# A change to a kernel

A Trainium2 kernel in raw Bass. Each change is traced through the code before it is run; then its result is given, and at the end why.

## The inputs

From the reference program:

~~~python
kernel_name = 'mk_metaformer_d1_conv_nchw256_r2_3c3033'
~~~

The reference program's inputs, by name, type and shape:

~~~text
x: float32 [1, 128, 40, 40]
L0_conv_w_qkv: float32 [384, 128]
L0_conv_b_qkv: float32 [384]
L0_conv_w_proj: float32 [128, 128]
L0_conv_b_proj: float32 [128]
L0_ffn_router_w: float32 [8, 128]
L0_ffn_w1: float32 [8, 128, 128]
L0_ffn_b1: float32 [8, 128]
L0_ffn_w2: float32 [8, 128, 128]
L0_ffn_b2: float32 [8, 128]
~~~

## The kernel

This version passes the check below. Parts that the changes do not touch are left out, as marked.

~~~python
from contextlib import ExitStack
import numpy as np
import concourse.bass as bass
from concourse import mybir
F32 = mybir.dt.float32
I32 = mybir.dt.int32
ALU = mybir.AluOpType
ACT = mybir.ActivationFunctionType
AX = mybir.AxisListType.X
C = 128
HEADS = 8
HC = C // HEADS
SZ = 40
L = SZ * SZ
K = 17
PAD = K // 2
K2 = K * K
PS = SZ + 2 * PAD
IMG = 3168
IMGP = PS + IMG
SLAB = (PS + 1) * K
NU = 9
FRONT, REAR = C - 1 - K, C - 1
GAP = REAR + FRONT
ZBUF = GAP + C * SLAB
NZK, NZV = 4, 4
SKEW = 1079
BIG = 1e30
Q = 400
NQ = L // Q
NB = 3
NC3 = 3 * C + K
KTW = NU * C + K
GW = 26
YP = SZ + 2 * 8 - 1
KH = SZ + 8
BOFF = 135
BW = 334
TKW = 216
NCC = HC - 1
GIMG = (SZ - 1) * PS + SZ + NCC
TW = 32
NTW = C // TW
TS = TW // HC
NPS = TS + 1
PW, PL = 34, 8
PN = PL + PW * SZ + 4
NR = 23
E8 = 8
TT = 100
NT = L // TT
def lanes():
    s = C - 1 - np.arange(C)
    co = 97 * s % C
    assert ((K2 * co) % C == s).all()
    return s, co, K2 * co // C
# ... lines 57 to 80 left out
    hot = (hs[:, None] == np.arange(8)[None]) & (r[:, None] != 0)
# ... lines 82 to 92 left out
    off, at, parts = 0, {}, []
    for n, a in t.items():
        a = np.asarray(a, np.float32).reshape(C, -1)
        at[n] = (off, a.shape[1])
        off += a.shape[1]
        parts.append(a)
    return at, np.ascontiguousarray(np.concatenate(parts, 1))
CAT, CTAB = consts()
def touched_tile(u, i):
    top = 8 * u + TS * i + NPS - 2
    ys = [y for y in range(SZ) if 8 * u + TS * i - GW <= y + y // HC <= top]
    return (ys[0], ys[-1] + 1) if ys else None
def blocks(x, t):
    pos = []
    for k in range(4 * t, 4 * t + 4):
        for h in range(8):
            if 0 <= k - h < SZ:
                pos += [K * k - h + x, K * k - h + x + HC - 1]
    return [d for d in (0, 1) if min(pos) // C <= t // 2 + d <= max(pos) // C]
def turns(x):
    olds = [x - 2, x - 1] if x >= 2 else [x - 1]
    if len(olds) == 2 and olds[0] // K == olds[1] // K:
        return [("turn2", olds[0] % K, olds[0] // K)]
    return [("turn1", o % K, o // K) for o in olds]
def program(nc, x_in, wq_t, wqr_t, wk_t, wv_t, wp_t, bq_rot, bq_s, bkv, bproj, rw_t, w1, b1_t, w2, b2, ctab, out):
    with ExitStack() as ctx:
        def sb(name, cols, dt=F32):
            return ctx.enter_context(nc.sbuf_tensor(name, [C, cols], dt))
        def sem(name):
            return ctx.enter_context(nc.semaphore(name))
        def dram(name, n):
            return nc.dram_tensor(name, [n], F32, kind="Internal")
        def v(t, off, *dims, parts=C, p0=0):
            pitch = t[:].ap[0][0]
            return bass.AP(t[:].tensor, t[:].offset + p0 * pitch + off, [[pitch, parts]] + [list(d) for d in dims])
        def dv(t, off, *dims):
            return bass.AP(t[:].tensor, off, [list(d) for d in dims])
        con = sb("con", CTAB.shape[1])
        def cv(name, *dims, off=0, parts=C):
            o, n = CAT[name]
            return v(con, o + off, *(dims or [(1, n)]), parts=parts)
        kimg, vimg = sb("kimg", IMGP), sb("vimg", IMGP)
        xt, xln = sb("xt", L), sb("xln", L)
        qrot, sbd, ebd = sb("qrot", SZ * YP), sb("sbd", SZ * YP), sb("ebd", L)
        wide = sb("wide", 2 * L)
        frot = wide[:, 0:L]
        tok = frot
        lg = wide[:, L:2 * L]
        qy = ebd
        den, rt = sb("den", SZ * NB), sb("rt", SZ * NB)
        uv = [sb(f"uv{i}", SLAB) for i in range(2)]
        sk = [sb(f"sk{i}", NU * C) for i in range(2)]
        zt = sb("zt", 3 * NU * C)
        slabs = sb("slabs", 2 * NU * C + 2 * KTW + 4 * 8 * KH + 2 * 8 * KH)
        sv = [slabs[:, i * NU * C:(i + 1) * NU * C] for i in range(2)]
        a0 = 2 * NU * C
        kt = [slabs[:, a0 + i * KTW:a0 + (i + 1) * KTW] for i in range(2)]
        a0 += 2 * KTW
        wb = [slabs[:, a0 + i * 8 * KH:a0 + (i + 1) * 8 * KH] for i in range(4)]
        a0 += 4 * 8 * KH
        inj = [slabs[:, a0 + i * 8 * KH:a0 + (i + 1) * 8 * KH] for i in range(2)]
        scn, exb = sb("scn", 2 * NB * NC3), sb("exb", 2 * NB * NC3)
        ex = [exb[:, i * NB * NC3:(i + 1) * NB * NC3] for i in range(2)]
        lowest = sb("lowest", 2 * NB)
        pm = [sb(f"pm{i}", PN) for i in range(2)]
        mx = [sb(f"mx{i}", 4 * SZ) for i in range(2)]
        hotp = [sb(f"hotp{i}", 8 * SZ) for i in range(2)]
        osel = sb("osel", NPS * SZ)
        pr = [sb(f"pr{i}", L) for i in range(2)]
        wq2, wqr, wk, wv, wp = sb("wq2", 2 * C), sb("wqr", C), sb("wk", C), sb("wv", C), sb("wp", C)
        qspread = [sv, kt]
        prod = [pr[0], pr[1], ebd, pr[1]]
        gk, gk_own = wide, scn
        gv, gv_own = zt, kimg
        rexp = zt
        bqr, bqs, bk2, bp = sb("bqr", SZ), sb("bqs", HC), sb("bk2", 2), sb("bp", 1)
        rw, b1s, b2s = sb("rw", E8), sb("b1s", E8), sb("b2s", C)
        w1s, w2s = sk
        mean_w = sb("mean_w", C)
        epst = sb("epst", 2)
        stat = sb("stat", 2 * NT)
        hb = [v((kimg, vimg)[e // 4], e % 4 * Q, (1, Q)) for e in range(E8)]
        hw = [v(scn, i * Q, (1, Q)) for i in range(2)]
        combt = sbd
        ps = ctx.enter_context(nc.psum_tensor("ps", [C, 8 * 512], F32))
        def bank(b, *dims, off=0, parts=C, p0=0):
            return v(ps, 512 * b + off, *dims, parts=parts, p0=p0)
        kimd, vimd = dram("kimd", (C + 2 * HC) * IMGP), dram("vimd", (C + 2 * HC) * IMGP)
        zsl = dram("zsl", (NZK + NZV) * ZBUF + GAP)
        frd = dram("frd", 2 * C * L)
        combd = dram("combd", E8 * L)
        names = """x_in w_q w_kv w_late consts const_set zero_img zero_buf gaps_in
            mean_ready centred sq_ready var_ready std_ready rstd_ready rstd_spread normed
            k_ready v_ready k_copied v_copied qt_ready qt_copied q_spread
            bq_scaled qy_ready qy_copied qr_ready qr_copied
            kim_out kim_in vim_out vim_in gk_ready gv_ready
            zslab zt_ready zt_copied
            pq_ready kprod kpair kacc sb_copied
            slab_copied w_ready inj_ready kt_half kt_turned scores_done shifted exps pt_done mask_ready masked
            hot eb_red av_done o_used fd_ready
            eb_perm vprod vacc rot_out nat_in zsum rden rexp_ready r_nat att_nat proj_done
            resid logit_ready route comb_ready comb_t comb_copied
            h_ready comb_out c_ready gelu_done weighted y_done y_evac y_sum out_sent""".split()
        S = {n: sem(n) for n in names}
        zstored = [sem(f"zstored{i}") for i in range(2)]
        zskewed = [sem(f"zskewed{i}") for i in range(2)]
        stored = [sem(f"stored{i}") for i in range(2)]
        skewv = [sem(f"skewv{i}") for i in range(2)]
        weights_in = [sem(f"weights_in{k}") for k in range(1, NQ)]
        block = ctx.enter_context(nc.Block())
        ZORDER = (1, 2, 3, 0)
        RROWS = ((0, 16, 0), (9, 32, 16), (25, 40, 39))
        ROT = []
        for y in range(SZ):
            if not ROT or K * y // C != K * ROT[-1][0] // C:
                ROT.append([y, y])
            ROT[-1][1] = y + 1
        def zt_bank(n, g):
            return (4, 4, 0, 3)[n] + g if n < 3 else (3, 0, 1)[g]
        def zrow(b):
            return b * ZBUF + GAP
        def store_slab(eng, b, src, done):
            eng.dma_start(dv(zsl, zrow(b), (SLAB, C), (1, SLAB)), src[:]).then_inc(done, 16)
        def load_skewed(eng, b, dst, off, done):
            eng.dma_start(v(dst, off, (1, SKEW)),
                          dv(zsl, zrow(b) - FRONT, (SLAB + 1, C), (1, SKEW))).then_inc(done, 16)
        def images_out(eng, img, d, done):
            eng.dma_start(dv(d, 0, (IMGP, C), (1, IMGP)), img[:]).then_inc(done, 16)
            eng.dma_start(dv(d, C * IMGP, (IMGP, 2 * HC), (1, IMGP)), v(img, 0, (1, IMGP), parts=2 * HC)).then_inc(done, 16)
        def images_in(eng, d, before, own, done):
            n = 8 * NCC
            eng.dma_start(v(before, 0, (1, GIMG), parts=n),
                          dv(d, (2 * HC + 1) * IMGP + 17 * PS + K + 1 - HC, (IMGP + 1, NCC), (HC * IMGP, 8), (1, GIMG))
                          ).then_inc(done, 16)
            eng.dma_start(v(own, 0, (1, GIMG), parts=n),
                          dv(d, K + 1 - HC, (IMGP + 1, NCC), (HC * IMGP, 8), (1, GIMG))).then_inc(done, 16)
        def live(cc):
            return 8 * (NCC - cc)
        def weight_slab(j, e):
            return v(slabs, 2 * Q * e + Q * j, (1, Q))
        def weight_last(e):
            return v((qrot, ebd)[e // 4], e % 4 * Q, (1, Q))
        def lgv(i, *dims):
            return v(lg, i * NT * 8, *(dims or [(8, NT), (1, 8)]), parts=TT)
        mm = nc.tensor.matmul
        NROUTE = 26
        @block.sync
        def _(sp):
            sp.wait_ge(S["const_set"], 4)
            for k in range(NQ):
                sp.dma_start(xt[:, k * Q:(k + 1) * Q], x_in[:, k * Q:(k + 1) * Q]).then_inc(S["x_in"], 16)
            sp.dma_start(wk[:], wk_t).then_inc(S["w_kv"], 16)
            sp.dma_start(wv[:], wv_t).then_inc(S["w_kv"], 16)
            sp.dma_start(bk2[:], bkv).then_inc(S["w_kv"], 16)
            sp.dma_start(bp[:], bproj).then_inc(S["w_late"], 16)
            sp.dma_start(wp[:], wp_t).then_inc(S["w_late"], 16)
            sp.dma_start(rw[:], rw_t).then_inc(S["w_late"], 16)
            sp.dma_start(b1s[:], b1_t).then_inc(S["w_late"], 16)
            sp.dma_start(b2s[0:E8, :], b2).then_inc(S["w_late"], 16)
            sp.wait_ge(S["zero_buf"], 1)
            n = NZK + NZV + 1
# ... lines 254 to 256 left out
            def zk_store(n):
                sp.wait_ge(S["zslab"], n + 1)
                store_slab(sp, ZORDER[n], uv[n & 1], zstored[n & 1])
            def zk_load(n):
                sp.wait_ge(zstored[n & 1], 16 * (n // 2 + 1))
                if n >= 2:
                    sp.wait_ge(S["zt_ready"], 3 * (n - 1))
                load_skewed(sp, ZORDER[n], sk[n & 1], K * ZORDER[n], zskewed[n & 1])
            sp.wait_ge(S["zero_buf"], 4)
            sp.wait_ge(S["gaps_in"], 16)
            sp.wait_ge(S["kim_out"], 32)
            sp.wait_ge(S["normed"], NQ)
            images_in(sp, kimd, gk, gk_own, S["kim_in"])
            zk_store(0)
            zk_store(1)
            zk_load(0)
            zk_load(1)
            zk_store(2)
            zk_store(3)
            zk_load(2)
            zk_load(3)
            sp.wait_ge(S["v_copied"], NQ)
            images_out(sp, vimg, vimd, S["vim_out"])
            def store(x):
                sp.wait_ge(S["slab_copied"], x + 1)
                if x >= NZV:
                    sp.wait_ge(skewv[x & 1], 16 * ((x - NZV) // 2 + 1))
                store_slab(sp, NZK + x % NZV, uv[x & 1], stored[x & 1])
            def load(x):
                sp.wait_ge(stored[x & 1], 16 * (x // 2 + 1))
                if x < 2:
                    sp.wait_ge(S["pq_ready"], NQ * NCC)
                else:
                    sp.wait_ge(S["av_done"], x - 1)
                load_skewed(sp, NZK + x % NZV, sv[x & 1], 0, skewv[x & 1])
            store(0)
            store(1)
            load(0)
            load(1)
            for i in range(SZ):
                if i + 2 < SZ:
                    store(i + 2)
                if i == 0:
                    sp.wait_ge(S["zt_ready"], 3 * NZK)
                    sp.dma_start(v(w1s, 0, (C, E8), (1, C)), w1.rearrange("e d f -> d e f")).then_inc(S["w_late"], 16)
                    sp.dma_start(v(w2s, 0, (C, E8), (1, C)), w2.rearrange("e d f -> d e f")).then_inc(S["w_late"], 16)
                if 2 <= i:
                    load(i)
                if i == SZ - 3:
                    sp.wait_ge(S["kt_turned"], 36)
                    sp.wait_ge(S["vim_out"], 32)
                    sp.wait_ge(S["kim_out"], 32)
                    images_in(sp, vimd, gv, gv_own, S["vim_in"])
            sp.wait_ge(S["fd_ready"], SZ)
            for i in range(2):
                sp.dma_start(dv(frd, i * C * L, (L, C), (1, L)), frot[:]).then_inc(S["rot_out"], 16)
            sp.wait_ge(S["rot_out"], 32)
            sp.wait_ge(S["inj_ready"], SZ)
            for y0, y1 in ROT:
                r0 = K * y0 % C
                sp.dma_start(v(sbd, y0 * SZ, (SZ, y1 - y0), (1, SZ)),
                             dv(frd, r0 * L + y0 * SZ, (L, C), (K * L + SZ, y1 - y0), (1, SZ))
                             ).then_inc(S["nat_in"], 16)
# ... lines 320 to 333 left out
        def _(pool):
            gp = nc.gpsimd
            gp.memset(pm[0][:], 0.0).then_inc(S["zero_buf"], 1)
            gp.memset(kimg[:], 0.0).then_inc(S["zero_img"], 1)
            gp.memset(vimg[:], 0.0).then_inc(S["zero_img"], 1)
            pool.wait_ge(S["x_in"], 16 * NQ)
            pool.dma_start(con[:], ctab).then_inc(S["consts"], 16)
            gp.memset(pm[1][:], 0.0).then_inc(S["zero_buf"], 1)
            for i in range(2):
                gp.memset(sk[i][:], 0.0).then_inc(S["zero_buf"], 1)
            for i in range(2):
                gp.memset(v(sv[i], SKEW, (1, NU * C - SKEW)), 0.0).then_inc(S["zero_buf"], 1)
                gp.memset(v(kt[i], NU * C, (1, K)), 0.0).then_inc(S["zero_buf"], 1)
            gp.memset(qrot[:], 0.0).then_inc(S["zero_buf"], 1)
            gp.memset(sbd[:], 0.0).then_inc(S["zero_buf"], 1)
            def spread(x):
                if x >= 2:
                    pool.wait_ge(S["scores_done"], NB * (x - 1))
                for d in range(2):
                    gp.tensor_tensor(v(wb[2 * (x & 1) + d], 0, (64, 6), (8, 8), (1, 8)),
                                     cv("band", (8, 6), (K, 8), (1, 8), off=BOFF - 7 + x - C * d),
                                     v(qrot, x * YP, (8, 6), (1, 8), (1, 8)), ALU.mult).then_inc(S["w_ready"], 1)
            def boundary(x):
                gp.tensor_tensor(v(inj[x & 1], 0, (8, KH), (1, 8)), cv("hot_rev", (0, KH), (1, 8)),
                                 v(sbd, x * YP, (1, KH), (1, 8)), ALU.mult).then_inc(S["inj_ready"], 1)
            def mask(x):
                if x >= 2:
                    pool.wait_ge(S["masked"], x - 1)
                gp.tensor_tensor(v(mx[x & 1], 0, (SZ, 4), (1, SZ)), cv("rm", (SZ, 4), (1, SZ)),
                                 cv("cm", (SZ, 4), (0, SZ), off=x), ALU.mult).then_inc(S["mask_ready"], 1)
            def pick(x):
                pool.wait_ge(S["masked"], x + 1)
                if x >= 2:
                    pool.wait_ge(S["eb_red"], x - 1)
                gp.tensor_tensor(v(hotp[x & 1], 0, (8 * HC, 2), (8, HC), (1, 8)),
                                 v(pm[x & 1], PL, (HC * PW + 1, 2), (PW, HC), (1, 8)),
                                 cv("hot", (0, 2), (0, HC), (1, 8)), ALU.mult)
                gp.tensor_tensor(v(hotp[x & 1], 16 * HC, (8, 8), (1, 8)),
                                 v(pm[x & 1], PL + 2 * (HC * PW + 1), (PW, 8), (1, 8)),
                                 cv("hot", (0, 8), (1, 8)), ALU.mult).then_inc(S["hot"], 1)
            pool.wait_ge(S["consts"], 16)
            pool.wait_ge(S["qr_copied"], NQ)
            spread(0)
            spread(1)
            mask(0)
            mask(1)
            pool.wait_ge(S["sb_copied"], NQ)
            boundary(0)
            boundary(1)
            for i in range(SZ + 2):
                if 2 <= i + 1 < SZ:
                    spread(i + 1)
# ... lines 386 to 390 left out
                if i == SZ - 1:
                    pool.wait_ge(S["vim_in"], 32)
                    gp.tensor_tensor(v(gv, 0, (1, GIMG), parts=8 * NCC), v(gv, 0, (1, GIMG), parts=8 * NCC),
                                     v(gv_own, 0, (1, GIMG), parts=8 * NCC), ALU.subtract).then_inc(S["gv_ready"], 1)
            for k in range(NQ):
                pool.wait_ge(S["y_evac"], k + 1)
                gp.tensor_tensor(xln[:, k * Q:(k + 1) * Q], xln[:, k * Q:(k + 1) * Q],
                                 tok[:, k * Q:(k + 1) * Q], ALU.add).then_inc(S["y_sum"], 1)
        def norm_scalar(act, n0, src, dst, eps):
            for k in range(NQ):
                act.wait_ge(S["centred"], n0 + k + 1)
                nc.scalar.activation(dst[:, k * Q:(k + 1) * Q], src[:, k * Q:(k + 1) * Q], ACT.Square
                                     ).then_inc(S["sq_ready"], 1)
            act.wait_ge(S["var_ready"], n0 // NQ + 1)
            nc.scalar.activation(v(stat, 0, (1, NT), parts=TT), bank(0, (1, NT), parts=TT), ACT.Sqrt,
                                 bias=epst[0:TT, eps:eps + 1]).then_inc(S["std_ready"], 1)
        @block.scalar
        def _(act):
# ... lines 409 to 416 left out
            act.wait_ge(S["w_kv"], 48)
            def image(dst, b, ready, copied):
                act.wait_ge(S["zero_img"], b + 1)
                for k in range(NQ):
                    act.wait_ge(S[ready], k + 1)
                    nc.scalar.activation(v(dst, (PAD + 1 + 10 * k) * PS + PAD, (PS, 10), (1, SZ)),
                                         bank(k, (SZ, 10), (1, SZ)), ACT.Identity,
                                         bias=bk2[:, b:b + 1]).then_inc(S[copied], 1)
            def slab_of(img, x, dst):
                return nc.scalar.activation(v(dst, 0, (K, PS + 1), (1, K)), v(img, x, (PS, PS + 1), (1, K)), ACT.Copy)
            def zslab(n):
                act.wait_ge(S["k_copied"], NQ)
                if n >= 2:
                    act.wait_ge(zstored[n & 1], 16 * (n // 2))
                slab_of(kimg, K * ZORDER[n], uv[n & 1]).then_inc(S["zslab"], 1)
            def slab(x):
                if x < 2:
                    act.wait_ge(zstored[x & 1], 32)
                else:
                    act.wait_ge(stored[x & 1], 16 * (x // 2))
                slab_of(vimg, x, uv[x & 1]).then_inc(S["slab_copied"], 1)
            image(kimg, 0, "k_ready", "k_copied")
            zslab(0)
# ... lines 440 to 447 left out
            def zt_copy(n):
                for g in range(3):
                    act.wait_ge(S["zt_ready"], 3 * n + g + 1)
                    w = (4, 4, 1)[g] * C
                    if ZORDER[n]:
                        dst = [v(zt, (ZORDER[n] - 1) * NU * C + 4 * g * C, (1, w))]
                    else:
                        dst = [v(kt[i], 4 * g * C, (1, w)) for i in range(2)]
                    for d in dst:
                        last = nc.scalar.activation(d, bank(zt_bank(n, g), (1, w)), ACT.Copy)
                    last.then_inc(S["zt_copied"], 1)
# ... lines 459 to 481 left out
            def exps(x):
                if x >= 2:
                    act.wait_ge(S["pt_done"], x - 1)
                for g in range(NB):
                    act.wait_ge(S["shifted"], NB * x + g + 1)
                    a = g * NC3
                    nc.scalar.activation(v(ex[x & 1], a, (1, NC3)), v(scn, (x & 1) * NB * NC3 + a, (1, NC3)), ACT.Exp,
                                         scale=-1.0, bias=lowest[:, NB * (x & 1) + g:NB * (x & 1) + g + 1],
                                         accum_out=den[:, NB * x + g:NB * x + g + 1]).then_inc(S["exps"], 1)
# ... lines 491 to 498 left out
            def gelu(k, e, at):
                t = E8 * k + e
                act.wait_ge(S["h_ready"], t + 1)
                if at:
                    act.wait_ge(S["weighted"], t - (E8 - 1))
                nc.scalar.activation(hb[e], bank(e & 3 if at else e % 3, (1, Q)), ACT.Gelu, bias=b1s[:, e:e + 1]
                                     ).then_inc(S["gelu_done"], 1)
# ... lines 506 to 536 left out
        def _(pe):
# ... lines 538 to 540 left out
            for k in range(NQ):
                pe.wait_ge(S["normed"], k + 1)
                mm(bank(k, (1, Q)), wk[:], xln[:, k * Q:(k + 1) * Q], start=True, stop=True).then_inc(S["k_ready"], 1)
            pe.wait_ge(S["w_q"], 80)
            for t in range(NT):
# ... lines 546 to 549 left out
            for k in range(NQ):
                pe.wait_ge(S["k_copied"], k + 1)
                mm(bank(k, (1, Q)), wv[:], xln[:, k * Q:(k + 1) * Q], start=True, stop=True).then_inc(S["v_ready"], 1)
            for k in range(NQ):
                pe.wait_ge(S["qt_copied"], k + 1)
# ... lines 555 to 566 left out
            def zturn(n):
                pe.wait_ge(zskewed[n & 1], 16 * (n // 2 + 1))
                for g in range(3):
                    if n == 0:
                        pe.wait_ge(S["qy_copied"], NQ)
                    elif n == 1:
                        pe.wait_ge(S["zt_copied"], 3)
                    elif n == 2:
                        pe.wait_ge(S["kprod"], NQ * NCC)
                    else:
                        pe.wait_ge(S["zt_copied"], (6, 7, 8)[g])
                    for i in range((4, 4, 1)[g]):
                        last = nc.tensor.transpose(bank(zt_bank(n, g), (1, C), off=i * C),
                                                   v(sk[n & 1], (4 * g + i) * C, (1, C)), cv("ident", (1, C)))
                    last.then_inc(S["zt_ready"], 1)
            for cc in range(NCC + 3):
                for k in range(NQ):
                    if cc < NCC:
                        if cc == 0:
                            pe.wait_ge(S["qr_copied"], k + 1)
                        else:
                            pe.wait_ge(S["kprod"], NQ * (cc - 1) + k + 1)
# ... lines 589 to 597 left out
                if cc >= 2:
                    pair = cc // 2 - 1
                    pe.wait_ge(S["kpair"], pair + 1)
                    if pair == 0:
                        pe.wait_ge(S["zt_copied"], 6)
                    n = live(2 * pair)
                    for k in (0, 1) if cc % 2 == 0 else (2, 3):
                        last = mm(bank(4 + k, (1, Q)), cv("unperm", (1, C), parts=n),
                                  v(prod[2 * pair & 3], k * Q, (1, Q), parts=n),
                                  start=(pair == 0), stop=(2 * pair == NCC - 1), skip_group_check=True)
                    if cc & 1:
                        last.then_inc(S["kacc"], 1)
            def scores(x):
                for g in range(NB):
                    if g == 0:
                        if x == 0:
                            pe.wait_ge(S["zt_copied"], 3 * NZK)
                        else:
                            pe.wait_ge(S["kt_turned"], x)
                        pe.wait_ge(S["w_ready"], 2 * x + 2)
                        pe.wait_ge(S["inj_ready"], x + 1)
                    if x >= 1:
                        pe.wait_ge(S["shifted"], NB * (x - 1) + g + 1)
                    need = {i: blocks(x, NTW * g + i) for i in range(NTW)}
                    def score(i, n):
                        t = NTW * g + i
                        d = need[i][n]
                        mm(bank(g, (1, NC3), parts=TW, p0=TW * i), v(wb[2 * (x & 1) + d], t * TW, (1, TW)),
                           v(kt[x & 1], (t // 2 + d) * C, (1, NC3)), start=(n == 0), stop=False, skip_group_check=True)
                    def join(i):
                        t = NTW * g + i
                        return mm(bank(g, (1, C), parts=TW, p0=TW * i), v(inj[x & 1], t * TW, (1, TW)),
                                  cv("ident", (1, C)), start=False, stop=True, skip_group_check=True)
                    for i in range(NTW):
                        score(i, 0)
                    twice = [i for i in range(NTW) if len(need[i]) == 2]
                    for i in twice:
                        score(i, 1)
                    for i in [i for i in range(NTW) if i not in twice] + twice:
                        last = join(i)
                    last.then_inc(S["scores_done"], 1)
            def turn_probs(x):
                if x >= 1:
                    pe.wait_ge(S["masked"], x)
                for g in range(NB):
                    pe.wait_ge(S["exps"], NB * x + g + 1)
                    for lw in range(3):
                        nc.tensor.transpose(bank(3 + lw, (8, HC), (7, 8), off=C * g + 7),
                                            v(ex[x & 1], g * NC3 + lw * C, (1, C)), cv("ident", (1, C)))
                    last = mm(bank(7, (2, HC), (1, 2), off=2 * HC * g + 1, parts=K),
                              v(ex[x & 1], g * NC3 + 3 * C, (1, K)), cv("ident", (8, HC), (1, 2), off=6),
                              start=True, stop=True, skip_group_check=True)
                last.then_inc(S["pt_done"], 1)
            def products(x):
                pe.wait_ge(S["masked"], x + 1)
                pe.wait_ge(skewv[x & 1], 16 * (x // 2 + 1))
                if x >= 1:
                    pe.wait_ge(S["o_used"], x)
                parts = [(u, i, *touched_tile(u, i)) for u in range(NU) for i in range(NTW) if touched_tile(u, i)]
                for u, i, a, z in parts:
                    at0 = PL + PW * a + 8 * u + TS * i - 1 - a
                    final = not any(q[0] > u and q[1] == i for q in parts)
                    last = mm(bank(6, (1, NPS * (z - a)), off=NPS * a, parts=TW, p0=TW * i),
                              v(sv[x & 1], u * C + TW * i, (1, TW)),
                              v(pm[x & 1], at0, (PW - 1, z - a), (1, NPS)),
                              start=(u == 0), stop=final, skip_group_check=True)
                last.then_inc(S["av_done"], 1)
            pe.wait_ge(S["sb_copied"], NQ)
            zturn(2)
            zturn(3)
            for i in range(SZ + 2):
# ... lines 669 to 672 left out
                if 0 <= i - 2 < SZ:
                    products(i - 2)
            pe.wait_ge(S["shifted"], NB * SZ)
            pe.wait_ge(S["masked"], SZ)
            pe.wait_ge(S["o_used"], SZ)
            for k in range(NQ):
                pe.wait_ge(S["eb_red"], SZ)
                mm(bank(k, (1, Q)), cv("perm"), ebd[:, k * Q:(k + 1) * Q], start=True, stop=True
                   ).then_inc(S["eb_perm"], 1)
# ... lines 682 to 689 left out
            pe.wait_ge(S["vprod"], NQ * NCC)
            pe.wait_ge(S["rexp_ready"], NB)
            for k in range(NQ):
                first = True
# ... lines 694 to 701 left out
                last.then_inc(S["r_nat"], 1)
            pe.wait_ge(S["w_late"], 16 * 7)
            for k in range(NQ):
                pe.wait_ge(S["att_nat"], k + 1)
                mm(bank(k, (1, Q)), wp[:], frot[:, k * Q:(k + 1) * Q], start=True, stop=True
                   ).then_inc(S["proj_done"], 1)
            def logits():
                for t in range(NT):
                    last = mm(bank(3, (1, 8), off=8 * t, parts=TT), tok[:, t * TT:(t + 1) * TT], rw[:],
                              start=True, stop=True, skip_group_check=True)
                last.then_inc(S["logit_ready"], 1)
            norm_tensor(pe, NQ, xt, lambda k: [(S["resid"], k + 1)], logits)
            pe.wait_ge(S["normed"], NQ + 1)
            def up(k, e, at):
                t = E8 * k + e
                if at:
                    pe.wait_ge(S["gelu_done"], t - 3)
                elif e >= 3:
                    pe.wait_ge(S["gelu_done"], e - 2)
                mm(bank(e & 3 if at else e % 3, (1, Q)), v(w1s, e * C, (1, C)), v(xln, k * Q, (1, Q)),
                   start=True, stop=True).then_inc(S["h_ready"], 1)
            def spread(e):
                if e >= 2:
                    pe.wait_ge(S["weighted"], e - 1)
                for i in range(4):
                    last = nc.tensor.transpose(bank(2 + (e & 1), (1, TT), off=TT * i),
                                               v(lg, E8 * i + e, (0, C), parts=TT),
                                               cv("ident", (1, TT), parts=TT))
                last.then_inc(S["c_ready"], 1)
            def down(k, e, at):
                t = E8 * k + e
                if e == 0:
                    if at:
                        pe.wait_ge(S["y_evac"], k)
                    mm(bank(4, (1, Q)), b2s[:], v(combt, k * Q, (1, Q)),
                       start=True, stop=False, skip_group_check=True).then_inc(S["y_done"], 1)
                pe.wait_ge(S["weighted"], t + 1)
                mm(bank(4, (1, Q)), v(w2s, e * C, (1, C)), hw[e & 1], start=False, stop=(e == E8 - 1),
                   skip_group_check=True).then_inc(S["y_done"], 1)
# ... lines 741 to 763 left out
            def chunk(k, last):
                for e in range(E8):
                    if e < E8 - 2:
                        up(k, e + 2, 1)
                    elif not last:
                        up(k + 1, e - (E8 - 2), 1)
                    down(k, e, 1)
# ... lines 771 to 773 left out
        def normalise(dve, n0, k, cen, dst):
            c = slice(k * Q, (k + 1) * Q)
            dve.wait_ge(S["rstd_spread"], n0 + k + 1)
            nc.vector.tensor_tensor(dst[:, c], cen[:, c], bank(4 + k, (1, Q)), ALU.mult).then_inc(S["normed"], 1)
        def norm_vector(dve, n0, src, cen, dst, chunks):
            for k in range(NQ):
                c = slice(k * Q, (k + 1) * Q)
                dve.wait_ge(S["mean_ready"], n0 + k + 1)
                nc.vector.tensor_tensor(cen[:, c], src[:, c], bank(k, (1, Q)), ALU.subtract).then_inc(S["centred"], 1)
            dve.wait_ge(S["std_ready"], n0 // NQ + 1)
            nc.vector.reciprocal(v(stat, NT, (1, NT), parts=TT), v(stat, 0, (1, NT), parts=TT)).then_inc(S["rstd_ready"], 1)
            for k in range(chunks):
                normalise(dve, n0, k, cen, dst)
        @block.vector
        def _(dve):
# ... lines 789 to 813 left out
            for cc in range(NCC):
                n = live(cc)
                if cc >= 4 and cc % 2 == 0:
                    dve.wait_ge(S["kacc"], cc // 2 - 1)
                if cc >= 3 and cc % 2:
                    dve.wait_ge(S["kpair"], cc // 2)
                for k in range(NQ):
                    dve.wait_ge(S["pq_ready"], NQ * cc + k + 1)
                    nc.vector.scalar_tensor_tensor(v(prod[cc & 3], k * Q, (SZ, 10), (1, SZ), parts=n),
                                                   bank(k, (SZ, 10), (1, SZ), parts=n), bqs[0:n, cc:cc + 1],
                                                   v(gk, cc + 10 * k * PS, (PS, 10), (1, SZ), parts=n),
                                                   ALU.add, ALU.mult).then_inc(S["kprod"], 1)
                if cc & 1:
                    a, b = prod[cc & 2], prod[(cc & 2) + 1]
# ... lines 828 to 830 left out
                elif cc == NCC - 1:
                    dve.wait_ge(S["kprod"], NQ * NCC)
                    nc.vector.memset(rt[:], 0.0).then_inc(S["kpair"], 1)
            halves = [0]
            def turn(x):
                dve.wait_ge(S["zt_copied"], 3 * NZK)
                if x >= 2:
                    dve.wait_ge(S["scores_done"], NB * (x - 1))
                todo = turns(x)
                for n, (name, ph, a) in enumerate(todo):
                    if n:
                        last.then_inc(S["kt_half"], 1)
                        halves[0] += 1
                        dve.wait_ge(S["kt_half"], halves[0])
                    last = nc.vector.copy_predicated(v(kt[x & 1], 0, (C, NU), (1, C)),
                                                     cv(name, (9, NU), (1, C), off=(1 - C - ph) % K).bitcast(I32),
                                                     v(zt, a * NU * C, (C, NU), (1, C)))
                last.then_inc(S["kt_turned"], 1)
            def shift(x, g):
                dve.wait_ge(S["scores_done"], NB * x + g + 1)
                if x >= 2:
                    dve.wait_ge(S["exps"], NB * (x - 2) + g + 1)
                i = NB * (x & 1) + g
                nc.vector.tensor_tensor_reduce(v(scn, i * NC3, (1, NC3)), bank(g, (1, NC3)), cv("pos"), 1.0, 3e38,
                                               ALU.add, ALU.min, lowest[:, i:i + 1]).then_inc(S["shifted"], 1)
            def weigh(x):
                dve.wait_ge(S["pt_done"], x + 1)
                dve.wait_ge(S["mask_ready"], x + 1)
                if x >= 2:
                    dve.wait_ge(S["av_done"], x - 1)
                    dve.wait_ge(S["hot"], x - 1)
                p_, m_ = pm[x & 1], mx[x & 1]
                for a, n in ((0, HC), (1, HC), (2, 8)):
                    tt(v(p_, PL + a * (HC * PW + 1), (PW, n), (8, 3), (1, 8)),
                       bank(3, (8, n), (512, 3), (1, 8), off=56 + 8 * HC * a),
                       v(m_, HC * a, (1, n), (SZ, 3), (0, 8)), ALU.mult)
                tt(v(p_, PL + 24, (HC * PW + 1, 2), (PW, HC), (1, 2), parts=K),
                   bank(7, (2 * HC, 2), (2, HC), (1, 2), off=2, parts=K),
                   v(m_, 3 * SZ, (HC, 2), (1, HC), (0, 2), parts=K), ALU.mult)
                tt(v(p_, PL + 24 + 2 * (HC * PW + 1), (PW, 8), (1, 2), parts=K),
                   bank(7, (2, 8), (1, 2), off=2 + 4 * HC, parts=K),
                   v(m_, 3 * SZ + 2 * HC, (1, 8), (0, 2), parts=K), ALU.mult).then_inc(S["masked"], 1)
            def pick_out(x):
                dve.wait_ge(S["av_done"], x + 1)
                if x >= 1:
                    dve.wait_ge(S["fd_ready"], x)
                tt(osel[:], bank(6, (1, NPS * SZ)), cv("slot_o"), ALU.mult).then_inc(S["o_used"], 1)
            def boundary_probs(x):
                dve.wait_ge(S["hot"], x + 1)
                nc.vector.tensor_reduce(v(ebd, x, (SZ, SZ)), v(hotp[x & 1], 0, (8, SZ), (1, 8)), AX, ALU.add
                                        ).then_inc(S["eb_red"], 1)
            def pick_sum(x):
                dve.wait_ge(S["o_used"], x + 1)
                nc.vector.tensor_reduce(v(frot, x, (SZ, SZ)), v(osel, 0, (NPS, SZ), (1, NPS)), AX, ALU.add
                                        ).then_inc(S["fd_ready"], 1)
            dve.wait_ge(S["consts"], 16)
            dve.wait_ge(S["kacc"], HC // 2)
            turn(1)
            for i in range(SZ + 3):
                if 0 <= i - 3 < SZ:
                    pick_out(i - 3)
                    boundary_probs(i - 3)
                    pick_sum(i - 3)
                if 2 <= i + 1 < SZ:
                    turn(i + 1)
                if i < SZ:
                    for g in range(NB):
                        shift(i, g)
                if 0 <= i - 1 < SZ:
                    weigh(i - 1)
            dve.wait_ge(S["exps"], NB * SZ)
            nc.vector.reciprocal(rt[:], den[:]).then_inc(S["rden"], 1)
            dve.wait_ge(S["gv_ready"], 1)
            for cc in range(NCC):
                n = live(cc)
                if cc >= 2:
                    dve.wait_ge(S["vacc"], cc - 1)
                for k in range(NQ):
                    dve.wait_ge(S["eb_perm"], k + 1)
                    tt(v(pr[cc & 1], k * Q, (SZ, 10), (1, SZ), parts=n), bank(k, (SZ, 10), (1, SZ), parts=n),
                       v(gv, cc + 10 * k * PS, (PS, 10), (1, SZ), parts=n), ALU.mult).then_inc(S["vprod"], 1)
            dve.wait_ge(S["rden"], 1)
            dve.wait_ge(S["vprod"], NQ * NCC)
            for g, (a, z, o) in enumerate(RROWS):
                tt(v(rexp, SZ * o, (SZ, z - a), (1, SZ)), v(rt, g, (0, z - a), (NB, SZ)),
                   cv("row_of", (1, z - a), (0, SZ), off=a - (HC * g - 7)), ALU.mult).then_inc(S["rexp_ready"], 1)
            dve.wait_ge(S["nat_in"], 16 * len(ROT))
            dve.wait_ge(S["vacc"], NCC)
            for k in range(NQ):
                c = slice(k * Q, (k + 1) * Q)
                tt(sbd[:, c], sbd[:, c], bank(4 + k, (1, Q)), ALU.add).then_inc(S["zsum"], 1)
            for k in range(NQ):
                c = slice(k * Q, (k + 1) * Q)
                dve.wait_ge(S["zsum"], k + 1)
                dve.wait_ge(S["r_nat"], k + 1)
                tt(frot[:, c], sbd[:, c], bank(k, (1, Q)), ALU.mult).then_inc(S["att_nat"], 1)
            for k in range(NQ):
                c = slice(k * Q, (k + 1) * Q)
# ... lines 929 to 933 left out
            count = [0]
            def link(ins, last=False, chunk=None):
                count[0] += 1
                ins.then_inc(S["route"], 1)
                if chunk is not None:
                    normalise(dve, NQ, chunk, tok, xln)
                if not last:
                    dve.wait_ge(S["route"], count[0])
            col = lambda i, bc=False: v(lg, 11 * NT * 8 + i * NT, (1, NT), *([(0, 8)] if bc else []), parts=TT)
            iota = cv("iota", (0, NT), (1, 8), parts=TT)
# ... lines 944 to 971 left out
            def weighted(k, e, at, weight):
                t = E8 * k + e
                dve.wait_ge(S["gelu_done"], t + 1)
                if at == 0:
                    dve.wait_ge(S["c_ready"], t + 1)
                if e >= 2:
                    dve.wait_ge(S["y_done"], (E8 + 1) * k + e)
                elif at:
                    dve.wait_ge(S["y_done"], (E8 + 1) * k + e - 1)
                tt(hw[e & 1], hb[e], weight, ALU.mult
                   ).then_inc(S["weighted"], 1)
            def finish(k):
                dve.wait_ge(S["y_done"], (E8 + 1) * k + E8 + 1)
                tt(v(tok, k * Q, (1, Q)), v(xt, k * Q, (1, Q)), bank(4, (1, Q)), ALU.add).then_inc(S["y_evac"], 1)
# ... lines 986 to 997 left out
def kernel(x, L0_conv_w_qkv, L0_conv_b_qkv, L0_conv_w_proj, L0_conv_b_proj,
# ... lines 999 to 1022 left out
    args = [nc.dram_tensor(n, list(a.shape), F32, kind="ExternalInput").ap() for n, a in arrays.items()]
    out = nc.dram_tensor("out", [C, L], F32, kind="ExternalOutput").ap()
# ... lines 1025 to 1028 left out
~~~

## The check

Each version is built for the chip and then run in the instruction-level simulator with its race detector on. The run must end, and the outputs must be finite and agree with the reference within bounds. A version can fail by a data race, a semaphore race, a deadlock, NaN or inf, wrong values, a read of memory that it has not written, or a refusal by the build. The simulator fills memory that was never written with NaN and refuses most reads of bytes that still belong to an earlier tile.

## Change 1, to the kernel above

~~~diff
--- before.py
+++ after.py
@@ -34,9 +34,11 @@
 GW = 26
 YP = SZ + 2 * 8 - 1
 KH = SZ + 8
-BOFF = 135
-BW = 334
+BOFF = 80
+BW = 208
+HB = C // 2
 TKW = 216
+NSPLIT = 4
 NCC = HC - 1
 GIMG = (SZ - 1) * PS + SZ + NCC
 TW = 32
@@ -102,13 +104,18 @@
     top = 8 * u + TS * i + NPS - 2
     ys = [y for y in range(SZ) if 8 * u + TS * i - GW <= y + y // HC <= top]
     return (ys[0], ys[-1] + 1) if ys else None
-def blocks(x, t):
-    pos = []
-    for k in range(4 * t, 4 * t + 4):
-        for h in range(8):
-            if 0 <= k - h < SZ:
-                pos += [K * k - h + x, K * k - h + x + HC - 1]
-    return [d for d in (0, 1) if min(pos) // C <= t // 2 + d <= max(pos) // C]
+def halves_of(x):
+    full, split = [], []
+    for t in range(NB * NTW):
+        pos = [K * k - h + x + e for k in range(4 * t, 4 * t + 4) for h in range(8) if 0 <= k - h < SZ for e in (0, HC - 1)]
+        if min(pos) >= HB * (t + 1):
+            full.append(1)
+        else:
+            full.append(0)
+            if max(pos) >= HB * (t + 2):
+                split.append(t)
+    assert full == sorted(full) and all(b - a == 1 for a, b in zip(split, split[1:])) and len(split) <= NSPLIT
+    return full, split
 def turns(x):
     olds = [x - 2, x - 1] if x >= 2 else [x - 1]
     if len(olds) == 2 and olds[0] // K == olds[1] // K:
@@ -148,7 +155,8 @@
         a0 = 2 * NU * C
         kt = [slabs[:, a0 + i * KTW:a0 + (i + 1) * KTW] for i in range(2)]
         a0 += 2 * KTW
-        wb = [slabs[:, a0 + i * 8 * KH:a0 + (i + 1) * 8 * KH] for i in range(4)]
+        wb = [slabs[:, a0 + i * 8 * KH:a0 + (i + 1) * 8 * KH] for i in range(2)]
+        wsplit = [slabs[:, a0 + (i + 2) * 8 * KH:a0 + (i + 3) * 8 * KH] for i in range(2)]
         a0 += 4 * 8 * KH
         inj = [slabs[:, a0 + i * 8 * KH:a0 + (i + 1) * 8 * KH] for i in range(2)]
         scn, exb = sb("scn", 2 * NB * NC3), sb("exb", 2 * NB * NC3)
@@ -158,7 +166,9 @@
         mx = [sb(f"mx{i}", 4 * SZ) for i in range(2)]
         hotp = [sb(f"hotp{i}", 8 * SZ) for i in range(2)]
         osel = sb("osel", NPS * SZ)
-        pr = [sb(f"pr{i}", L) for i in range(2)]
+        prb = sb("prb", 2 * L)
+        pr = [prb[:, i * L:(i + 1) * L] for i in range(2)]
+        kh = [prb[:, i * KTW:(i + 1) * KTW] for i in range(2)]
         wq2, wqr, wk, wv, wp = sb("wq2", 2 * C), sb("wqr", C), sb("wk", C), sb("wv", C), sb("wp", C)
         qspread = [sv, kt]
         prod = [pr[0], pr[1], ebd, pr[1]]
@@ -189,7 +199,7 @@
             zslab zt_ready zt_copied
             pq_ready kprod kpair kacc sb_copied
             slab_copied w_ready inj_ready kt_half kt_turned scores_done shifted exps pt_done mask_ready masked
-            hot eb_red av_done o_used fd_ready
+            kh_zero hot eb_red av_done o_used fd_ready
             eb_perm vprod vacc rot_out nat_in zsum rden rexp_ready r_nat att_nat proj_done
             resid logit_ready route comb_ready comb_t comb_copied
             h_ready comb_out c_ready gelu_done weighted y_done y_evac y_sum out_sent""".split()
@@ -198,6 +208,7 @@
         zskewed = [sem(f"zskewed{i}") for i in range(2)]
         stored = [sem(f"stored{i}") for i in range(2)]
         skewv = [sem(f"skewv{i}") for i in range(2)]
+        kh_in = [sem(f"kh_in{i}") for i in range(2)]
         weights_in = [sem(f"weights_in{k}") for k in range(1, NQ)]
         block = ctx.enter_context(nc.Block())
         ZORDER = (1, 2, 3, 0)
@@ -234,6 +245,12 @@
             return v((qrot, ebd)[e // 4], e % 4 * Q, (1, Q))
         def lgv(i, *dims):
             return v(lg, i * NT * 8, *(dims or [(8, NT), (1, 8)]), parts=TT)
+        def bands_until(x):
+            n = 0
+            for i in range(x + 1):
+                full, split = halves_of(i)
+                n += 1 + (1 in full) + bool(split)
+            return n
         mm = nc.tensor.matmul
         NROUTE = 26
         @block.sync
@@ -289,13 +306,26 @@
                 else:
                     sp.wait_ge(S["av_done"], x - 1)
                 load_skewed(sp, NZK + x % NZV, sv[x & 1], 0, skewv[x & 1])
+            def half_blocks(x):
+                if x == 0:
+                    sp.wait_ge(S["zt_copied"], 3 * NZK)
+                    sp.wait_ge(S["kacc"], HC // 2)
+                else:
+                    sp.wait_ge(S["kt_turned"], x)
+                a, b = kh[x & 1], kt[x & 1]
+                sp.dma_start(v(a, 0, (1, KTW), parts=HB), v(b, 0, (1, KTW), parts=HB, p0=HB)).then_inc(kh_in[x & 1], 16)
+                sp.dma_start(v(a, 0, (1, KTW - C), parts=HB, p0=HB), v(b, C, (1, KTW - C), parts=HB)
+                             ).then_inc(kh_in[x & 1], 16)
             store(0)
             store(1)
             load(0)
             load(1)
+            half_blocks(0)
+            half_blocks(1)
             for i in range(SZ):
                 if i + 2 < SZ:
                     store(i + 2)
+                    half_blocks(i + 2)
                 if i == 0:
                     sp.wait_ge(S["zt_ready"], 3 * NZK)
                     sp.dma_start(v(w1s, 0, (C, E8), (1, C)), w1.rearrange("e d f -> d e f")).then_inc(S["w_late"], 16)
@@ -346,13 +376,20 @@
                 gp.memset(v(kt[i], NU * C, (1, K)), 0.0).then_inc(S["zero_buf"], 1)
             gp.memset(qrot[:], 0.0).then_inc(S["zero_buf"], 1)
             gp.memset(sbd[:], 0.0).then_inc(S["zero_buf"], 1)
+            def band(x, dst, a, z, n):
+                gp.tensor_tensor(v(dst, 0, (TW, z - a), (8, 4), (1, 8)),
+                                 cv("band", (4, z - a), (K, 4), (1, 8), off=BOFF - 7 + x + 4 * a - HB * n),
+                                 v(qrot, x * YP + 4 * a, (4, z - a), (1, 4), (1, 8)), ALU.mult).then_inc(S["w_ready"], 1)
             def spread(x):
                 if x >= 2:
                     pool.wait_ge(S["scores_done"], NB * (x - 1))
-                for d in range(2):
-                    gp.tensor_tensor(v(wb[2 * (x & 1) + d], 0, (64, 6), (8, 8), (1, 8)),
-                                     cv("band", (8, 6), (K, 8), (1, 8), off=BOFF - 7 + x - C * d),
-                                     v(qrot, x * YP, (8, 6), (1, 8), (1, 8)), ALU.mult).then_inc(S["w_ready"], 1)
+                full, split = halves_of(x)
+                z = full.count(0)
+                band(x, wb[x & 1], 0, z, 0)
+                if z < NB * NTW:
+                    band(x, v(wb[x & 1], TW * z, (1, TW)), z, NB * NTW, 1)
+                if split:
+                    band(x, wsplit[x & 1], split[0], split[-1] + 1, 2)
             def boundary(x):
                 gp.tensor_tensor(v(inj[x & 1], 0, (8, KH), (1, 8)), cv("hot_rev", (0, KH), (1, 8)),
                                  v(sbd, x * YP, (1, KH), (1, 8)), ALU.mult).then_inc(S["inj_ready"], 1)
@@ -608,31 +645,32 @@
                     if cc & 1:
                         last.then_inc(S["kacc"], 1)
             def scores(x):
+                full, split = halves_of(x)
                 for g in range(NB):
                     if g == 0:
                         if x == 0:
                             pe.wait_ge(S["zt_copied"], 3 * NZK)
                         else:
                             pe.wait_ge(S["kt_turned"], x)
-                        pe.wait_ge(S["w_ready"], 2 * x + 2)
+                        pe.wait_ge(kh_in[x & 1], 32 * (x // 2 + 1))
+                        pe.wait_ge(S["kh_zero"], 2)
+                        pe.wait_ge(S["w_ready"], bands_until(x))
                         pe.wait_ge(S["inj_ready"], x + 1)
                     if x >= 1:
                         pe.wait_ge(S["shifted"], NB * (x - 1) + g + 1)
-                    need = {i: blocks(x, NTW * g + i) for i in range(NTW)}
-                    def score(i, n):
-                        t = NTW * g + i
-                        d = need[i][n]
-                        mm(bank(g, (1, NC3), parts=TW, p0=TW * i), v(wb[2 * (x & 1) + d], t * TW, (1, TW)),
-                           v(kt[x & 1], (t // 2 + d) * C, (1, NC3)), start=(n == 0), stop=False, skip_group_check=True)
+                    def score(i, n, w, first):
+                        b = NTW * g + i + n
+                        mm(bank(g, (1, NC3), parts=TW, p0=TW * i), w, v((kt, kh)[b & 1][x & 1], b // 2 * C, (1, NC3)),
+                           start=first, stop=False, skip_group_check=True)
                     def join(i):
                         t = NTW * g + i
                         return mm(bank(g, (1, C), parts=TW, p0=TW * i), v(inj[x & 1], t * TW, (1, TW)),
                                   cv("ident", (1, C)), start=False, stop=True, skip_group_check=True)
                     for i in range(NTW):
-                        score(i, 0)
-                    twice = [i for i in range(NTW) if len(need[i]) == 2]
+                        score(i, full[NTW * g + i], v(wb[x & 1], (NTW * g + i) * TW, (1, TW)), True)
+                    twice = [t - NTW * g for t in split if t // NTW == g]
                     for i in twice:
-                        score(i, 1)
+                        score(i, 2, v(wsplit[x & 1], (NTW * g + i - split[0]) * TW, (1, TW)), False)
                     for i in [i for i in range(NTW) if i not in twice] + twice:
                         last = join(i)
                     last.then_inc(S["scores_done"], 1)
@@ -644,6 +682,7 @@
                     for lw in range(3):
                         nc.tensor.transpose(bank(3 + lw, (8, HC), (7, 8), off=C * g + 7),
                                             v(ex[x & 1], g * NC3 + lw * C, (1, C)), cv("ident", (1, C)))
+                for g in range(NB):
                     last = mm(bank(7, (2, HC), (1, 2), off=2 * HC * g + 1, parts=K),
                               v(ex[x & 1], g * NC3 + 3 * C, (1, K)), cv("ident", (8, HC), (1, 2), off=6),
                               start=True, stop=True, skip_group_check=True)
@@ -885,17 +924,20 @@
                                         ).then_inc(S["fd_ready"], 1)
             dve.wait_ge(S["consts"], 16)
             dve.wait_ge(S["kacc"], HC // 2)
+            for i in range(2):
+                nc.vector.memset(v(kh[i], KTW - C, (1, C)), 0.0).then_inc(S["kh_zero"], 1)
+            dve.wait_ge(S["kh_zero"], 2)
             turn(1)
             for i in range(SZ + 3):
                 if 0 <= i - 3 < SZ:
                     pick_out(i - 3)
                     boundary_probs(i - 3)
                     pick_sum(i - 3)
-                if 2 <= i + 1 < SZ:
-                    turn(i + 1)
                 if i < SZ:
                     for g in range(NB):
                         shift(i, g)
+                if i + 2 < SZ:
+                    turn(i + 2)
                 if 0 <= i - 1 < SZ:
                     weigh(i - 1)
             dve.wait_ge(S["exps"], NB * SZ)
~~~

### Trace

1. The diff, hunk by hunk.
- Constants: BOFF 80, BW 208, new HB = 64, NSPLIT = 4.
- `blocks` is replaced by `halves_of`, which returns a flag per tile and a list of split tiles.
- The four `wb` views become two `wb` and two `wsplit` over the same `slabs` columns.
- `pr` becomes two slices of `prb` (3200 columns); `kh` is two views of KTW columns over the same `prb`.
- New semaphores `kh_zero`, `kh_in0`, `kh_in1`; new helper `bands_until`.
- SP gains `half_blocks`, two SBUF-to-SBUF DMAs per row from `kt` to `kh`.
- Pool: `spread` now issues one to three `band` instructions.
- PE: `scores` uses 64-row block starts, reading `kt` or `kh`, with waits on `kh_in`, `kh_zero` and a new `w_ready` count.
- PE: `turn_probs` has its bank 7 matmuls in a loop of their own.
- DVE: two memsets of the `kh` tails, a wait on `kh_zero`, and `turn(i + 2)` placed after `shift(i)`.

2. Shapes. KTW = 9*128 + 17 = 1169. `kh[0]` is `prb` columns 0 to 1168, `kh[1]` 1169 to 2337, inside 3200. `wsplit` needs at most 4*32 = 128 columns of the 384 in its view. Space use is unchanged but for the constant table, which shrinks.

3. Band indices. The start is 73 + x + 4a - 64n, with steps 4, 17 and 1. For n = 0, x = 39: a tile is full when 68t - 7 + 39 >= 64(t+1), so t >= 8 and z = 8. The last index is 73 + 39 + 28 + 51 + 7 = 198, below 208. For n = 1, x = 39 the last is 9 + 39 + 44 + 58 = 150. For n = 2 a split tile needs about 4t + x >= 62, so the start is at least 7. The accesses fit. The contents of the band table are left out with `consts`, so its values cannot be checked here.

4. Waits on `w_ready`. `bands_until(x)` sums 1 + (1 in full) + bool(split) for rows 0 to x. `spread` issues one band for n = 0, one if z < 12, and one if split is non-empty. The counts agree. z cannot be 0, since tile 0 has a minimum near x - 7, far below 64.

5. Old readers of `prb`. Do the memsets and DMAs overwrite `prod` values still needed? `kacc` rises once per odd cc from 3 to 17, so it reaches 8 after the last pair; both `half_blocks(0)` and the memsets wait for 8 (`HC // 2`). The PE is then done with `prod`, and DVE has issued its last pair addition before the `rt` memset that raised `kpair`. The later `pr` writes in the value products follow `eb_perm`, behind all the scores. That is closed by `dve.wait_ge(S["eb_perm"], k + 1)`.

6. Two writers of `kh[0]`. DVE:
`nc.vector.memset(v(kh[i], KTW - C, (1, C)), 0.0).then_inc(S["kh_zero"], 1)`.
`v` has parts = C by default, so the memset covers partitions 0 to 127, columns 1041 to 1168.
SP, first DMA:
`sp.dma_start(v(a, 0, (1, KTW), parts=HB), v(b, 0, (1, KTW), parts=HB, p0=HB))`.
This covers partitions 0 to 63, columns 0 to 1168. The overlap is partitions 0 to 63, columns 1041 to 1168. Only the second DMA, with KTW - C columns on partitions 64 to 127, stays clear of the memset.

Is there an order between them for x = 0? SP waits for `zt_copied` 12 and `kacc` 8. `zt_copied` is raised by ACT and `kacc` by PE; neither follows the memset. The memset itself comes after `dve.wait_ge(S["kacc"], HC // 2)`, the same event that releases SP. `kh_zero` is waited for by DVE and by PE, never by SP. In the other direction, DVE before the memset waits for nothing that follows the DMA. So both are released by `kacc` = 8 and write the same bytes with no edge between them.

Could an earlier SP wait supply the edge? `load(0)` and `load(1)` wait for `stored` and `pq_ready`, which are met without the memset. `store(0)` and `store(1)` wait on ACT's `slab_copied`. None requires `kh_zero`. The Trainium skill's big-picture page says engines run in parallel and synchronise only through semaphores, so no implicit order exists.

7. Does PE's wait for both events repair it? PE waits for `kh_in` 32 and `kh_zero` 2 before reading, so reads follow both writes. The order of the two writes stays free, and a late memset would replace copied values by zero. The finding is a write-write race on `kh[0]`, present in the wait graph whatever the timing.

8. The other parity. For x = 1, `half_blocks(1)` waits for `kt_turned` 1. `turn(1)` comes after `dve.wait_ge(S["kh_zero"], 2)`, so the memset of `kh[1]` precedes that DMA. For x = 2 the wait on `kt_turned` 2 also stands behind it. Only row 0 is exposed.

9. Reuse in the middle, x = 20. `turn(20)` waits for `scores_done` 3*19 = 57, which is scores(18) finished, the last reader of `kh[0]` and `kt[0]`. `half_blocks(20)` waits for `kt_turned` 20, so the overwrite of `kh[0]` is ordered. `turn(22)` waits for 63, after scores(20), which waited for `kh_in[0]` at 32*11; so the DMA's read of `kt[0]` is over. `kh_in` has separate semaphores per parity and each pair must reach its full 32, as the skill's DMA page requires for completion.

10. Deadlock. SP at trip i stands at `half_blocks(i + 2)` until `turn(i + 2)`, which follows shift(i), hence scores(i), whose DMA was issued at trip i - 2. DVE before it needs products(i - 3), whose load was issued at trip i - 3. No cycle shows. At the end, i = 37 runs `half_blocks(39)` and `turn(39)`, which raises `kt_turned` to 39. The PE loop body is partly left out.

11. `turn_probs`: the bank 7 matmuls come after all `exps` waits, and `pt_done` is still on the last matmul. `ex` is read before that increment. The split only moves work within one in-order engine.

12. Weighing. The first fault met is the unordered pair of writes into `kh[0]`, partitions 0 to 63, columns 1041 to 1168, from the DVE memset and SP's first row-0 DMA. It is certain in the graph, and the race detector should report it at the start of the row loop. Wrong values from the unseen band table remain only a possibility. The forecast is a data race.

Verdict before the run: it fails with a data race (chance of passing: 4 in 100).

### Result

The version failed with a data race.

~~~text
RaceCondition: Single-core race (core 0)
WRITE(prb) without proper synchronization with prior op WRITE(prb) which is DVE instruction #92, but this WRITE is only synchronized with DVE instructions through #91. The current op is SDMA packets on HWDGE queue of SP (qSPDynamicHW) engines 0,1,2,3,4,5,6,7,8,9,10,11,12,13,14,15 (#31 on engine 0).
Prior Instruction I-6196 : DVE Memset wait:S[kacc]>=8 out=[dt.float32@prb_set+1041:[[3200, 128], [1, 128]]] mode=Const constant=0  update:S[kh_zero]++1
Current Instruction I-109 :  SP DMACopy wait:S[kacc]>=8 out=[dt.float32@prb_set:[[3200, 64], [1, 1169]]] in=[dt.float32@slabs_set+446848:[[6946, 64], [1, 1169]]] queue=qSPDynamicHW mode=Copy oob_is_err=True cce_op=AluOpType.bypass single_packet=False ant_dge_precooked=False  update:S[kh_in0]+=16
~~~

## Trying a fix

Step 6 found this fault. DVE #92 is the memset of `kh[0]` at column 1041; SP's I-109 is the first row-0 DMA, columns 0 to 1168. Both wait only for `kacc` 8. SP must also wait for `kh_zero` 2; by step 8, later copies already stand behind it.

~~~diff
--- before.py
+++ after.py
@@ -311,4 +311,5 @@
                     sp.wait_ge(S["zt_copied"], 3 * NZK)
                     sp.wait_ge(S["kacc"], HC // 2)
+                    sp.wait_ge(S["kh_zero"], 2)
                 else:
                     sp.wait_ge(S["kt_turned"], x)
~~~

Both row-0 DMAs now follow both memsets, so copied keys replace the zeros on partitions 0 to 63 and the zero tail stays on 64 to 127. The memsets need only `kacc` 8 and nothing from these DMAs, so no cycle arises. Later rows follow through `kt_turned`. The risk left is a fault hidden until now: the band table's unseen contents, or an order resting on left-out lines. Neither shows in the printed code. Chance of passing: 85 in 100.

The patched version gave wrong values.

~~~text
output 0 (1, 128, 40, 40): relative error 7.989e-02 (under 2e-2 is asked for); farthest at (0, 79, 28, 13): -1.2092701196670532 for 0.8553047776222229
~~~

### A second try, on top of the first

The first fault is gone; a value fault it hid now shows. `qrot` feeds a weight by partition, row `x` and y = k - h, so a partition must name one channel modulo 128. Heads h and h + 4 of one y lie in neighbouring tiles: k grows by 4 and pos by 68 - 4 = 64. With the old base, a multiple of 128, their partitions differed. The new base HB * b grows by 64 too, so with equal n both heads take the same `qrot` elements. The block starts `HB * b` and `kh` set this off: every odd block b multiplies a query half 64 partitions away. `band` must give odd blocks `qrot` with its halves exchanged. The idle `lg` (29 rows, 1595 columns) and 605 columns of `prb` behind `kh` can hold that copy.

~~~diff
--- before.py
+++ after.py
@@ -170,4 +170,5 @@
         pr = [prb[:, i * L:(i + 1) * L] for i in range(2)]
         kh = [prb[:, i * KTW:(i + 1) * KTW] for i in range(2)]
+        qswap = [(lg, 0, 29), (prb[:, 2 * KTW:2 * KTW + 11 * YP], 29, 11)]
         wq2, wqr, wk, wv, wp = sb("wq2", 2 * C), sb("wqr", C), sb("wk", C), sb("wv", C), sb("wp", C)
         qspread = [sv, kt]
@@ -200,5 +201,5 @@
             pq_ready kprod kpair kacc sb_copied
             slab_copied w_ready inj_ready kt_half kt_turned scores_done shifted exps pt_done mask_ready masked
-            kh_zero hot eb_red av_done o_used fd_ready
+            kh_zero qswap_in hot eb_red av_done o_used fd_ready
             eb_perm vprod vacc rot_out nat_in zsum rden rexp_ready r_nat att_nat proj_done
             resid logit_ready route comb_ready comb_t comb_copied
@@ -250,5 +251,5 @@
             for i in range(x + 1):
                 full, split = halves_of(i)
-                n += 1 + (1 in full) + bool(split)
+                n += 2 + min(2, full.count(1)) + min(2, len(split))
             return n
         mm = nc.tensor.matmul
@@ -322,4 +323,10 @@
             load(0)
             load(1)
+            sp.wait_ge(S["qr_copied"], NQ)
+            sp.wait_ge(S["kacc"], HC // 2)
+            for p0 in (0, HB):
+                for dst, x0, n in qswap:
+                    sp.dma_start(v(dst, 0, (1, n * YP), parts=HB, p0=p0),
+                                 v(qrot, x0 * YP, (1, n * YP), parts=HB, p0=HB - p0)).then_inc(S["qswap_in"], 16)
             half_blocks(0)
             half_blocks(1)
@@ -379,7 +386,13 @@
             gp.memset(sbd[:], 0.0).then_inc(S["zero_buf"], 1)
             def band(x, dst, a, z, n):
-                gp.tensor_tensor(v(dst, 0, (TW, z - a), (8, 4), (1, 8)),
-                                 cv("band", (4, z - a), (K, 4), (1, 8), off=BOFF - 7 + x + 4 * a - HB * n),
-                                 v(qrot, x * YP + 4 * a, (4, z - a), (1, 4), (1, 8)), ALU.mult).then_inc(S["w_ready"], 1)
+                for r in range(min(2, z - a)):
+                    m = (z - a - r + 1) // 2
+                    src, x0 = qrot, 0
+                    if (a + r + n) & 1:
+                        src, x0, _ = qswap[x >= 29]
+                    gp.tensor_tensor(v(dst, TW * r, (2 * TW, m), (8, 4), (1, 8)),
+                                     cv("band", (8, m), (K, 4), (1, 8), off=BOFF - 7 + x + 4 * (a + r) - HB * n),
+                                     v(src, (x - x0) * YP + 4 * (a + r), (8, m), (1, 4), (1, 8)), ALU.mult
+                                     ).then_inc(S["w_ready"], 1)
             def spread(x):
                 if x >= 2:
@@ -412,4 +425,5 @@
             pool.wait_ge(S["consts"], 16)
             pool.wait_ge(S["qr_copied"], NQ)
+            pool.wait_ge(S["qswap_in"], 64)
             spread(0)
             spread(1)
~~~

Odd blocks now read partition (c + 64) modulo 128 of `qrot`, so each head gets its own channels. `w_ready` counts two instructions for n = 0 and up to two for each other band, matching `bands_until`. Four copies make 64, released by `kacc` 8, which no later Pool work holds up. The likely risks are a left-out use of `lg` or `prb` during the rows, and a band table that differs from its reading here. Chance of passing: 77 in 100.

The patched version passed the check.

The patched version passed: the memset order and the exchanged half of `qrot` together cure race and values; it was not run on a chip. `spread(0)` now waits behind `kacc` 8, and bands take up to six instructions. "Idle `lg`" guessed at left-out lines. "Both wait only for `kacc` 8" is false: SP has `sp.wait_ge(S["zt_copied"], 3 * NZK)`. "The memsets need only `kacc` 8" leaves out `dve.wait_ge(S["consts"], 16)`. "The risk left" named two risks and missed the one that held, the head collision, which the printed code shows.

## Why change 1 failed

Two faults stood in the change. The first is decided by a plain rule: two writes to the same bytes from different engines need an edge between them, and the Trainium skill's overview says that engines synchronise only through semaphores. Before the change neither `kh` nor its two writers existed.

That order is also free on a chip, but the printed code reads no disputed byte. `kh` serves odd `b`. `b` = 13 would need tile 11 split: its highest position is 790 + x, below 832, so odd `b` stops at 11 and the reads of `kh` end before column 640 + 401 = 1041. The race alone would not change the outputs (not run).

The second fault changes them. When a block of positions starts at another multiple, everything multiplied along its partitions must be rotated by the same amount. The change rotated the keys by 64 and the band offsets with them, but not the query values. The old starts, (t // 2 + d) * 128, are whole turns of the 128 partitions and needed no rotation.

The trace in hindsight. The forecast of a data race was right, and steps 5 and 6 carry it: the same columns 1041 to 1168, no SP wait that follows the memset, and no DVE wait before the memset that follows the DMA.

Step 6 is false in "the same event that releases SP" and in "both are released by `kacc` = 8". SP also waits for `zt_copied` 12, which follows `zturn(3)`, and PE issues that after its last `kacc` matmul. So SP is released later than `kacc` 8, but nothing in that chain follows the memset, and the race stands.

Step 4 is false in "tile 0 has a minimum near x - 7": with k >= h required, the minimum is x, at k = h = 0. It is at most 39, so z is still above 0.

Step 7 asked whether PE's waits repair the race, but did not check that scores read the disputed columns; they do not.

Step 3 checked that the band indices fit and left wrong values to the unseen table. It did not ask which partition of `qrot` each index meets, which is where the values went wrong. The patched version passes with `BOFF`, `BW` and the band offsets of the change, so the table was not the fault. The PE loop body of step 10 stayed left out, but the patched version ran to its end.

To carry over. When a buffer is newly filled by both a memset and a DMA, compare their partition and column ranges, and look for a wait that orders the two writers. A later reader that waits for both does not order them. When a block start moves along the partitions, check every factor of the product for the same shift, beyond checking that the indices fit.
